# A change to a kernel

A Trainium2 kernel in Tile. Each change is traced through the code before it is run; then its result is given, and at the end why.

## The inputs

From the reference program:

~~~python
kernel_name = 'mk_adaln_d2_jaxref_r4_f5d11f'
~~~

The reference program's inputs, by name, type and shape:

~~~text
L0_attn_x: float32 [8, 512, 256]
L0_attn_norm_w: float32 [256]
L0_attn_Wq: float32 [256, 256]
L0_attn_Wk: float32 [256, 256]
L0_attn_Wv: float32 [256, 256]
L0_attn_Wqf: float32 [16, 16]
L0_attn_Wkf: float32 [16, 16]
L0_attn_Wout: float32 [512, 256]
L0_ffn_W_r: float32 [256, 256]
L0_ffn_W_k: float32 [256, 256]
L0_ffn_W_v: float32 [256, 256]
L0_ffn_mu_r: float32 [256]
L0_ffn_mu_k: float32 [256]
L0_c: float32 [8, 256]
L0_wmod: float32 [256, 1536]
L1_attn_w_qkv: float32 [256, 768]
L1_attn_w_proj: float32 [256, 256]
L1_attn_b_proj: float32 [256]
L1_ffn_w1_w: float32 [1024, 256]
L1_ffn_w1_s: float32 [1024]
L1_ffn_w2_w: float32 [1024, 256]
L1_ffn_w2_s: float32 [1024]
L1_ffn_h1_w: float32 [1024, 1024]
L1_ffn_h1_s: float32 [1024]
L1_ffn_h2_w: float32 [1024, 1024]
L1_ffn_h2_s: float32 [1024]
L1_ffn_w3_w: float32 [256, 1024]
L1_ffn_w3_s: float32 [256]
L1_c: float32 [8, 256]
L1_wmod: float32 [256, 1536]
~~~

## The kernel

This version passes the check below. Parts that the changes do not touch are left out, as marked.

~~~python
from contextlib import ExitStack
import concourse.bass as bass
import concourse.tile as tile
from concourse import mybir
from concourse.masks import make_identity
from concourse._compat import with_exitstack
FP = mybir.dt.float32
BF = mybir.dt.bfloat16
FR = mybir.dt.float32r
I32 = mybir.dt.int32
AF = mybir.ActivationFunctionType
ALU = mybir.AluOpType
AX = mybir.AxisListType
PSUM = bass.MemoryType.PSUM
P = 128
B, T, D = 8, 512, 256
H, HD = 16, 16
NTB = T // P
NC = D // P
NG = 4
DH = 1024
NF = DH // P
WIN = 64
BIG = 3.0e38
def bcast(ap, shape, axis):
    return ap.unsqueeze(axis).to_broadcast(list(shape))
@with_exitstack
def adaln_two_layers_kernel(ctx: ExitStack, tc: tile.TileContext, t, out):
    nc = tc.nc
    const = ctx.enter_context(tc.tile_pool(name="const", bufs=1))
    def load(pool, name, shape, src, eng=None):
        dst = pool.tile(list(shape), FP, name=name, tag=name)
        (eng or nc.sync).dma_start(out=dst, in_=src)
        return dst
    ini = ExitStack()
    ipool = ini.enter_context(tc.tile_pool(name="ini", bufs=1, side="right"))
# ... lines 37 to 42 left out
    ident = const.tile([P, P], FP, name="ident", tag="ident")
    make_identity(nc, ident)
    eps5 = const.tile([P, 1], FP, name="eps5", tag="eps5")
    nc.vector.memset(eps5, 1e-5)
    eps6 = const.tile([P, 1], FP, name="eps6", tag="eps6")
    nc.vector.memset(eps6, 1e-6)
    one = const.tile([P, 1], FP, name="one", tag="one")
    nc.vector.memset(one, 1.0)
    half = const.tile([P, 2], FP, name="half", tag="half")
# ... lines 52 to 55 left out
    mod = ipool.tile([B, 6, D], FP, name="mod", tag="mod")
    dram = ctx.enter_context(tc.tile_pool(name="dram", bufs=1, space=bass.MemoryType.DRAM))
    mod_dram = dram.tile([B, 6, D], FP, name="mod_dram", tag="mod_dram")
    modf = const.tile([P, 6, NC, B], FP, name="modf", tag="modf")
    with tc.tile_pool(name="ps_ini", bufs=4, space=PSUM) as psi:
        def clamp(dst, src):
            neg = ipool.tile([B, D], FP, name="neg", tag="neg", bufs=2)
            sgn = ipool.tile([B, D], FP, name="sgn", tag="sgn", bufs=2)
            val = ipool.tile([B, D], FP, name="val", tag="val", bufs=2)
            nc.vector.tensor_copy(val, src)
            nc.vector.tensor_scalar(neg, val, -1.0, 0.25, ALU.mult, ALU.max)
            nc.vector.tensor_tensor(neg, neg, val, ALU.max)
            nc.vector.tensor_scalar(sgn, val, 0.0, 2.0, ALU.is_ge, ALU.mult)
            nc.vector.scalar_tensor_tensor(dst, sgn, -1.0, neg, ALU.add, ALU.mult)
        sT = []
        for layer in range(2):
            s = ipool.tile([P, NC, B], FP, name=f"s{layer}", tag=f"s{layer}")
            nc.scalar.activation(s, c_sb[layer], AF.Silu)
            sT.append(s)
        def rows(layer, v):
            ps = psi.tile([P, 512], FP, name="psi", tag="psi")
            for k in range(NC):
                nc.tensor.matmul(
                    ps[:B, :D],
                    sT[layer][:, k, :],
                    wm_sb[layer][:, k, v * D : (v + 1) * D],
                    start=(k == 0),
                    stop=(k == NC - 1),
                )
            return ps[:B, :D]
# ... lines 86 to 89 left out
        psf = psi.tile([P, 512], FP, name="psf", tag="psf", bufs=1)
# ... lines 91 to 105 left out
    x_mid = dram.tile([B, T, D], FP, name="x_mid", tag="x_mid")
    def layernorm(pool, x, bufs=2):
        st = pool.tile([P, NTB, 6], FP, name="st", tag="st", bufs=2)
        mv = pool.tile([P, NTB, 2], FP, name="mv", tag="mv", bufs=2)
        sd = pool.tile([P, NTB], FP, name="sd", tag="sd", bufs=2)
        rstd = pool.tile([P, NTB], FP, name="rstd", tag="rstd", bufs=2)
        xn = pool.tile([P, NTB, D], FP, name="xn", tag="xn", bufs=bufs)
# ... lines 113 to 122 left out
    def transposed(psum, src, put):
        for c in range(NC):
            ps = psum.tile([P, T], FP, name="mm", tag="mm")
            for j in range(NTB):
                nc.tensor.transpose(ps[:, j * P : (j + 1) * P], src[:, j, c * P : (c + 1) * P], ident)
            put(c, ps)
    def project(psum, w, col, src):
        ps = psum.tile([P, T], FP, name="mm", tag="mm")
        n = w.shape[1]
        for k in range(n):
            nc.tensor.matmul(
                ps, w[:, k, col : col + P], src[:, k, :T], start=(k == 0), stop=(k == n - 1)
            )
        return ps
    def project_rows(psum, src, w, put, col=0):
        n = w.shape[1]
        for j in range(0, NTB, 2):
            ps = psum.tile([P, 2, D], FP, name="mm", tag="mm")
# ... lines 141 to 150 left out
    def mod_rows(pool, b, first, n, bufs=2):
        bc = pool.tile([P, n, D], FP, name="bc", tag="bc", bufs=bufs)
        nc.sync.dma_start(out=bc, in_=mod_dram[b, first : first + n, :].partition_broadcast(P))
        return bc
    with ExitStack() as lctx:
        wp = lctx.enter_context(tc.tile_pool(name="w0", bufs=1))
        tok = lctx.enter_context(tc.tile_pool(name="tok0", bufs=1))
        fm = lctx.enter_context(tc.tile_pool(name="fm0", bufs=1))
        atp = lctx.enter_context(tc.tile_pool(name="at0", bufs=2))
        sc = lctx.enter_context(tc.tile_pool(name="sc0", bufs=3, space=PSUM))
        mm = lctx.enter_context(tc.tile_pool(name="mm0", bufs=2, space=PSUM))
        only0 = ExitStack()
        rp = only0.enter_context(tc.tile_pool(name="only0", bufs=1, side="right"))
        def weight(name, n=NC, cols=D):
            return load(rp, name, [P, n, cols], t[name].rearrange("(k p) n -> p k n", p=P))
        wqkv0 = wp.tile([P, NC, 3 * D], FP, name="wqkv", tag="wqkv")
# ... lines 167 to 179 left out
        wqk = wp.tile([P, P], FP, name="wqk", tag="wqk")
        wT = [rp.tile([P, P], FP, name=f"wT{i}", tag=f"wT{i}") for i in range(2)]
        ps = mm.tile([P, T], FP, name="mm", tag="mm")
# ... lines 183 to 187 left out
        wmask = rp.tile([P, 2, P], FP, name="wmask", tag="wmask")
# ... lines 189 to 200 left out
        hot = wp.tile([P, 2], FP, name="hot", tag="hot")
        for e in range(2):
            nc.vector.tensor_reduce(hot[:, e : e + 1], ident[:, 16 * (1 - e) :: 32], AX.X, ALU.add)
        hot2 = wp.tile([P, 2], FP, name="hot2", tag="hot2")
        nc.vector.tensor_scalar(hot2, hot, 2.0, None, ALU.mult)
        maxima = wp.tile([P, 8, P + 16], FP, name="maxima", tag="maxima")
        nc.gpsimd.memset(maxima, 0.0)
        vones = [wp.tile([P, NTB, H, 32], FP, name=f"vo{i}", tag=f"vo{i}") for i in range(2)]
        vswap = [rp.tile([P, NTB, H // 2, 32], FP, name=f"vs{i}", tag=f"vs{i}") for i in range(2)]
# ... lines 210 to 213 left out
        def when(time, what):
            plan.append((min(time, END0) + STEP0 * max(time - END0, 0.0), len(plan), what))
        def when1(time, what):
            slow = min(max(time, 0.0), END1)
            plan.append((20 * B + 0.6 + slow + STEP1 * (time - slow), len(plan), what))
        xs0, hTs, ready, ats, aws, sums, rows = {}, {}, {}, {}, {}, {}, {}
        def root(held, var, add):
            held["r"] = tok.tile([P, NTB], FP, name="rr", tag="rr", bufs=4)
            nc.scalar.activation(held["r"], var, AF.Ln, bias=add)
            nc.scalar.activation(held["r"], held["r"], AF.Exp, scale=-0.5)
        def better(held, var, add):
            r, v = held["r"], tok.tile([P, NTB], FP, name="rt", tag="rt", bufs=2)
            nc.vector.scalar_tensor_tensor(v, var, add, r, ALU.add, ALU.mult)
            nc.vector.tensor_tensor(v, v, r, ALU.mult)
            nc.vector.tensor_scalar(v, v, -0.5, 1.5, ALU.mult, ALU.add)
            nc.vector.tensor_tensor(r, r, v, ALU.mult)
        def normed(when, x, first, at_root, last, name, by_act=True):
            held = {}
            def stats(j):
                if j == 0:
                    held["st"] = tok.tile([P, NTB, 6], FP, name="st", tag="st", bufs=2)
                    held["mv"] = tok.tile([P, NTB, 2], FP, name="mv", tag="mv", bufs=2)
                nc.vector.bn_stats(held["st"][:, j, :], x()[:, j, :])
                nc.vector.bn_aggr(held["mv"][:, j, :], held["st"][:, j, :])
            def spread():
                better(held, held["mv"][:, :, 1], 1e-5)
                off = held["off"] = tok.tile([P, NTB], FP, name="off", tag="off", bufs=2)
                nc.vector.scalar_tensor_tensor(off, held["mv"][:, :, 0], -1.0, held["r"], ALU.mult, ALU.mult)
            def norm(j):
                if j == 0:
                    held["x"] = tok.tile([P, NTB, D], FP, name=name, tag=name)
                dst, src = held["x"][:, j, :], x()[:, j, :]
                r, off = held["r"][:, j : j + 1], held["off"][:, j : j + 1]
                if by_act:
                    nc.scalar.activation(dst, src, AF.Identity, bias=off, scale=r)
                else:
                    nc.vector.tensor_scalar(dst, src, r, off, ALU.mult, ALU.add)
# ... lines 251 to 256 left out
        def prepare(b):
            t0 = 20 * b
            held = {}
            def fetch():
                xs0[b] = tok.tile([P, NTB, D], FP, name="x", tag="x", bufs=4)
                nc.sync.dma_start(out=xs0[b], in_=t["L0_attn_x"][b].rearrange("(j p) d -> p j d", p=P))
                held["bc"] = mod_rows(rp, b, 0, 3, 1)
# ... lines 264 to 273 left out
            def modulated(i):
                h, x = ln["x"], xs0[b]
                if i < 2:
                    nc.gpsimd.tensor_tensor(h, h, row(i), (ALU.mult, ALU.add)[i])
                elif i == 2:
                    nc.gpsimd.tensor_tensor(h, h, row(2), ALU.mult)
                else:
                    nc.gpsimd.tensor_tensor(x, x, h, ALU.add)
            for i, at in enumerate((-16.5, -15.8, -11.9, -11.2)):
                when(t0 + at, lambda i=i: modulated(i))
            rms = {}
            def squares(j):
                if j == 0:
                    rms["ss"] = tok.tile([P, NTB], FP, name="ss", tag="ss", bufs=2)
                junk = tok.tile([P, T], BF, name="junk", tag="junk", bufs=2)[:, :D]
                nc.vector.tensor_tensor_reduce(
                    junk, ln["x"][:, j, :], ln["x"][:, j, :], 1.0 / D, 0.0, ALU.mult, ALU.add, rms["ss"][:, j : j + 1]
                )
            def scaled():
                held["hr"] = tok.tile([P, NTB, D], FP, name="hr", tag="hr")
                nc.gpsimd.tensor_tensor(held["hr"], ln["x"], bcast(rms["r"], [P, NTB, D], 2), ALU.mult)
            for j in range(NTB):
                when(t0 - 14.4 + 0.15 * j, lambda j=j: squares(j))
# ... lines 297 to 299 left out
            def by_features(c):
                ps = held["hT", c] = mm.tile([P, T], FP, name="mm", tag="mm")
                for j in range(NTB):
                    nc.tensor.transpose(ps[:, j * P : (j + 1) * P], held["hr"][:, j, c * P : (c + 1) * P], ident)
            def kept_features(c):
                if c == 0:
                    hTs[b] = fm.tile([P, NC, T], FP, name="hT", tag="hT")
                nc.scalar.copy(hTs[b][:, c, :], held.pop(("hT", c)))
# ... lines 308 to 310 left out
            def projected(c, which):
                if which == "m":
                    ps = mm.tile([P, T], FP, name="mm", tag="mm")
                    nc.tensor.matmul(ps, wqk, held["q", c], start=True, stop=True)
                else:
                    ps = project(mm, wq if which == "q" else wk, c * P, hTs[b])
                held[which, c, "ps"] = ps
            def whole(c):
                held["q", c] = tok.tile([P, T], FP, name="qf", tag="flat", bufs=2)
                nc.vector.tensor_copy(held["q", c], held["q", c, "ps"])
            def apart(c, which, e):
                if e == 0:
                    ready[b, c, which] = fm.tile(
# ... lines 324 to 342 left out
            def values_of(j):
                ps = held["v", j] = mm.tile([P, 2, D], FP, name="mm", tag="mm")
                for i in range(2):
                    for k in range(NC):
                        nc.tensor.matmul(
                            ps[:, i, :],
                            hTs[b][:, k, (j + i) * P : (j + i + 1) * P],
                            wv[:, k, :],
                            start=(k == 0),
                            stop=(k == NC - 1),
                        )
            def kept_values(j, e):
                vo, vs = vones[b % 2], vswap[b % 2]
                if e is None:
                    nc.scalar.copy(
                        vo[:, j : j + 2, :, 0:HD], held["v", j].rearrange("p j (h d) -> p j h d", d=HD)
                    )
                else:
                    here, there = slice(64 * e, 64 * e + 64), slice(64 - 64 * e, 128 - 64 * e)
                    src = vo[there, j : j + 2].rearrange("p j (q e) d -> p j q e d", e=2)
                    nc.vector.tensor_copy(vs[here, j : j + 2, :, 0:HD], src[:, :, :, e, 0:HD])
# ... lines 364 to 367 left out
        def lin_scores(m, e, bank, p, ps):
# ... lines 369 to 381 left out
            def post():
                at = ats[m, e, bank, p] = atp.tile(
                    [P, 2, T - P * min(bank, 1)], FP, name="at", tag=f"at{bank}", bufs=4 - bank
                )
                nc.scalar.activation(at, ps[:, :, :o], AF.Square, scale=0.5)
                for o0 in ((0,), (0,), (0, 256))[bank]:
                    d = at[:, :, o0 : o0 + P]
                    nc.gpsimd.affine_select(
                        out=d, in_=d, pattern=[[0, 2], [1, P]], compare_op=ALU.is_ge, fill=0.0,
                        base=0, channel_multiplier=-1,
                    )
            return mats, [post]
        def win_scores(m, h, p, ps):
            q, k = ready[m // 2, m % 2, "q"], ready[m // 2, m % 2, "k"]
            mats, posts = [], []
            for ii in range(4):
# ... lines 398 to 409 left out
                for i in range(2):
                    def post(i=i, ii=ii, blk=4 * h + ii):
                        junk = tok.tile([P, T], BF, name="junk", tag="junk", bufs=2)[:, :P]
                        col = 64 * p + 32 * i + 16
                        nc.vector.tensor_tensor_reduce(
                            junk, ps[:, i, ii * P : (ii + 1) * P], wmask[:, int(blk > 0), :], -1.0, BIG,
                            ALU.add, ALU.min, maxima[:, blk, col : col + 1],
                        )
                    posts.append(post)
            return mats, posts
        def shifted(m, e):
            b, c = m // 2, m % 2
            ps = sums["A", e] = mm.tile([P, T], FP, name="mm", tag="mm")
            here = slice(64 * e, 64 * e + 64)
            for i in range(8):
                nc.tensor.transpose(
                    ps[:, 64 * i : 64 * i + 64], maxima[here, i, 16 * e : 16 * e + P], ident[here, here]
                )
        def kept_shifted(m, e):
            qs = ready[m, "qs", e] = fm.tile([P, T], FP, name="qs", tag="qs", bufs=2)
            nc.vector.tensor_tensor(qs, sums["A", e], ready[m // 2, m % 2, "q"][:, e, :], ALU.add)
        def win_weights(m, h, p, ps):
# ... lines 432 to 446 left out
            def post():
                at = aws[m, h, p] = rp.tile([P, 2, T], FP, name="aw", tag="aw", bufs=4)
                n = T if h == 0 else T - 64
                nc.scalar.activation(at[:, :, :n], ps[:, :, :n], AF.Exp, scale=0.25)
                for e in range(2):
# ... lines 452 to 457 left out
                    for d, sign in cuts:
                        nc.gpsimd.affine_select(
                            out=d, in_=d, pattern=[[0, d.shape[1]], [sign, 64]], compare_op=ALU.is_ge, fill=0.0,
                            base=0, channel_multiplier=-sign,
# ... lines 462 to 464 left out
        def step(s):
            m, i = divmod(s, 10)
            todo = []
            if i in (0, 2, 4, 5, 7, 9):
                if m < 2 * B:
                    e, bank = divmod((0, 2, 4, 5, 7, 9).index(i), 3)
                    for p in range(2):
                        todo.append(lin_scores(m, e, bank, p, sc.tile([P, 2, T], FP, name="sc", tag="sc")))
            else:
                h, p = divmod((1, 3, 6, 8).index(i), 2)
                if m > 0:
                    todo.append(win_weights(m - 1, h, 1 - p, sc.tile([P, 2, T], FP, name="sc", tag="sc")))
                if m < 2 * B:
                    todo.append(win_scores(m, h, p, sc.tile([P, 2, T], FP, name="sc", tag="sc")))
# ... lines 479 to 486 left out
        def finish_step(s, i):
            for f in held_posts[s][i]:
                f()
        def lin_values(m, e):
            b, c = divmod(m, 2)
            sums[m, e] = mm.tile([P, T], FP, name="mm", tag="mm")
# ... lines 493 to 502 left out
        def win_values(m):
            b, c = divmod(m, 2)
            for e in range(2):
                sums[m, 2 + e] = mm.tile([P, T], FP, name="mm", tag="mm")
# ... lines 507 to 524 left out
        def kept_sums(m, i):
            ys = tok.tile([P, T], FP, name="ys", tag="ys", bufs=3)
            nc.scalar.copy(ys, sums[m, i])
            sums[m, i] = ys
        def by_tokens(m, i):
            ps = mm.tile([P, NTB, NG, 32], FP, name="mm", tag="mm")
            for j in range(NTB):
                nc.tensor.transpose(ps[:, j].rearrange("p g d -> p (g d)"), sums[m, i][:, j * P : (j + 1) * P], ident)
            sums[m, i] = ps
        def normalized(m, i):
            b, c = divmod(m, 2)
            e, n = i % 2, 2 * (i // 2) + c
            if e == 0:
                rows[b, n] = tok.tile([P, NTB, P], FP, name="rows", tag="rows", bufs=2)
            ps = sums.pop((m, i))
            rz = tok.tile([P, NTB, NG], FP, name="rz", tag="rz", bufs=2)
# ... lines 541 to 551 left out
        def finish(b):
            t0 = 20 * b
            held = {}
            def scaled_weights(i):
                bc = rp.tile([P, 1, D], FP, name="br", tag="br")
                nc.sync.dma_start(out=bc, in_=mod_dram[b, 2 + i : 3 + i, :].partition_broadcast(P))
                w, n = ((wout, 4), (wfv, 2))[i]
                held["w", i] = rp.tile([P, n, D], FP, name=f"ws{i}", tag=("xr", "ws1")[i])
                nc.gpsimd.tensor_tensor(held["w", i], w, bcast(bc[:, 0, :], [P, n, D], 1), ALU.mult)
            when(t0 + 26.0, lambda: scaled_weights(0))
            when(t0 + 41.2, lambda: scaled_weights(1))
            def features(c):
                ps = held["c", c] = mm.tile([P, T], FP, name="mm", tag="mm")
                for j in range(NTB):
                    nc.tensor.transpose(ps[:, j * P : (j + 1) * P], rows[b, c][:, j, :], ident)
            def kept_features(c):
                held["cat", c] = (rp if c else fm).tile([P, T], FP, name=f"cat{c}", tag=f"cat{c}", bufs=1 if c else 2)
                nc.scalar.copy(held["cat", c], held.pop(("c", c)))
            for c, at in enumerate((13.95, 23.95, 24.4, 34.4)):
                when(t0 + at, lambda c=c: features(c))
                when(t0 + at + 0.15, lambda c=c: kept_features(c))
            def token_product(key, w, n, src, j, i):
                if i == 0:
                    held[key] = mm.tile([P, 2, D], FP, name="mm", tag="mm")
                for k in range(n):
                    nc.tensor.matmul(
                        held[key][:, i, :],
                        src(k)[:, (j + i) * P : (j + i + 1) * P],
                        w[:, k, :],
                        start=(k == 0),
                        stop=(k == n - 1),
                    )
            def added(j):
                x = xs0[b]
                nc.vector.tensor_tensor(x[:, j : j + 2, :], x[:, j : j + 2, :], held.pop("o"), ALU.add)
# ... lines 587 to 590 left out
            ln = normed(
# ... lines 592 to 594 left out
                t0 + 36.5,
                [t0 + 37.4 + 0.15 * j for j in range(NTB)],
# ... lines 597 to 599 left out
            def by_features(c):
                ps = held["hT", c] = mm.tile([P, T], FP, name="mm", tag="mm")
                for j in range(NTB):
                    nc.tensor.transpose(ps[:, j * P : (j + 1) * P], ln["x"][:, j, c * P : (c + 1) * P], ident)
            def modulated(c):
                if c == 0:
                    held["h"] = rp.tile([P, NC, T + 1], FP, name="hf", tag="hf")
                    nc.vector.memset(held["h"][:, :, 0:1], 0.0)
                nc.scalar.activation(
                    held["h"][:, c, 1:],
                    held.pop(("hT", c)),
                    AF.Identity,
                    bias=modf[:, 0, c, b : b + 1],
                    scale=modf[:, 1, c, b : b + 1],
                )
# ... lines 615 to 617 left out
            def mixed(i, c):
                h = held["h"]
                if i == 0:
                    held["df"] = rp.tile([P, NC, T], FP, name="df", tag="df")
                    nc.gpsimd.tensor_tensor(held["df"], h[:, :, 1:], h[:, :, :T], ALU.subtract)
                    return
                name, mu = (None, ("xk", muk), ("xr", mur))[i]
                if c == 0:
                    held[name] = rp.tile([P, NC, T], FP, name=name, tag=name)
                nc.vector.scalar_tensor_tensor(
                    held[name][:, c, :], held["df"][:, c, :], mu[:, c : c + 1], h[:, c, :T], ALU.mult, ALU.add
                )
# ... lines 630 to 632 left out
            def keys(c):
                held["k", c] = project(mm, wfk, c * P, held["xk"])
            def squared(c):
                if c == 0:
                    held["ka"] = rp.tile([P, NC, T], FP, name="ka", tag="df")
                ps = held.pop(("k", c))
                if b < B - 1:
                    relu = tok.tile([P, T], FP, name="relu", tag="rot")
                else:
                    relu = rp.tile([P, 2, T], FP, name="relu", tag="aw", bufs=4)[:, 0, :]
                nc.scalar.activation(relu, ps, AF.Relu)
                nc.vector.tensor_tensor(held["ka"][:, c, :], ps, relu, ALU.mult)
# ... lines 645 to 647 left out
            def gate(j):
                if j == 0:
                    held["rg"] = rp.tile([P, NTB, D], FP, name="rg", tag="xk")
                nc.scalar.activation(held["rg"][:, j : j + 2, :], held.pop("r"), AF.Exp, scale=-1.0)
            def gate_of(i):
                if i == 0:
                    nc.scalar.activation(held["rg"], held["rg"], AF.Ln, bias=one)
                else:
                    nc.scalar.activation(held["rg"], held["rg"], AF.Exp, scale=-1.0)
# ... lines 657 to 662 left out
            def out_of(j, i):
                x = xs0[b]
                if i == 0:
                    r = held["rg"][:, j : j + 2, :]
                    nc.vector.tensor_tensor(r, r, held.pop("o"), ALU.mult)
                else:
                    nc.gpsimd.tensor_tensor(
                        x[:, j : j + 2, :], x[:, j : j + 2, :], held["rg"][:, j : j + 2, :], ALU.add
                    )
                    if j == 2:
                        nc.sync.dma_start(out=x_mid[b].rearrange("(j p) d -> p j d", p=P), in_=x)
# ... lines 674 to 700 left out
        def bring(i):
            if i == 0:
                got1["wqkv"] = wp.tile([P, NC, 3 * D], FP, name="wqkv", tag="wqkv")
                nc.sync.dma_start(out=got1["wqkv"], in_=t["L1_attn_w_qkv"].rearrange("(k p) n -> p k n", p=P))
            elif i == 1:
                got1["rope"] = fm.tile([P, 2, T], FP, name="rope", tag="qm", bufs=2)
                nc.sync.dma_start(out=got1["rope"][:, 0, :], in_=t["rope_cos"])
                nc.sync.dma_start(out=got1["rope"][:, 1, :], in_=t["rope_sin"])
            elif i == 2:
                cmask = got1["cmask"] = fm.tile([P, T], FP, name="cmask", tag="cat0", bufs=2)
                nc.gpsimd.memset(cmask, 0.0)
                diag = cmask[:, T - P : T]
                nc.gpsimd.affine_select(
                    out=diag, in_=diag, pattern=[[-1, P]], compare_op=ALU.is_ge, fill=-4e9, base=0, channel_multiplier=1
                )
            elif i == 3:
                home = [rp.tile([P, 2, T], FP, name="home", tag="aw", bufs=4) for _ in range(2)]
                got1["wproj"], wps[0] = (home[0][:, i, :].rearrange("p (k n) -> p k n", k=NC) for i in range(2))
                got1["bproj"], got1["bc"] = (home[1][:, 0, i * D : (i + 1) * D] for i in range(2))
                nc.sync.dma_start(out=got1["wproj"], in_=w_proj)
                nc.sync.dma_start(out=got1["bproj"], in_=t["L1_attn_b_proj"].partition_broadcast(P))
                nc.sync.dma_start(out=got1["bc"], in_=mod_dram[0, 4, :].partition_broadcast(P))
            else:
                only0.close()
                fpool = ctx.enter_context(tc.tile_pool(name="ffn_w", bufs=1, side="right"))
                lp = got1["lp"] = only1.enter_context(tc.tile_pool(name="only1", bufs=1, side="right"))
                got1["wproj"] = load(lp, "wproj", [P, NC, D], w_proj)
                got1["bproj"] = load(lp, "bproj", [P, D], t["L1_attn_b_proj"].partition_broadcast(P))
                for name, n, cols in (("w1T", NC, DH), ("w2T", NC, DH), ("w3T", NF, D)):
                    dst = full[name] = fpool.tile([P, n, cols], FR, name=name, tag=name)
                    nc.gpsimd.dma_start(out=dst, in_=t[name].rearrange("(k p) n -> p k n", p=P))
                for name in ("w1_s_cols", "w2_s_cols", "h1_s_cols", "h2_s_cols"):
                    full[name] = load(fpool, name, [P, NF], t[name])
                full["w3_s"] = load(fpool, "w3_s", [P, D], t["L1_ffn_w3_s"].partition_broadcast(P))
                full["x0"] = fpool.tile([P, NTB, D], FP, name="x0", tag="x0")
                full["low"] = fpool.tile([P, 22], FP, name="low", tag="low")
                full["flag"] = fpool.tile([1, 1], I32, name="flag", tag="flag")
        w_proj = t["L1_attn_w_proj"].rearrange("(k p) n -> p k n", p=P)
        only1, full = ExitStack(), {}
        for i, at in enumerate((146.2, 150.0, 157.0, 171.5)):
            when(at, lambda i=i: bring(i))
        when1(48.2, lambda: bring(4))
        raws = [
            t[name].rearrange("(m k p) n -> m p k n", p=P, k=1024 // cols)[m]
            for name, cols, ms in (("w1T", DH, 2), ("w2T", DH, 2), ("w3T", D, 2), ("h1T", DH, 8), ("h2T", DH, 8))
            for m in range(ms)
        ]
        def look(m):
            raw = looks[m] = got1["lp"].tile([P, 1024], FP, name="raw", tag="raw")
            nc.sync.dma_start(out=raw.rearrange("p (k n) -> p k n", k=raws[m].shape[1]), in_=raws[m])
        def low_bits(m, i):
            bits = looks[m].bitcast(I32)
            if i == 0:
                nc.vector.tensor_single_scalar(bits, bits, 0xFFF, ALU.bitwise_and)
            else:
                nc.vector.tensor_reduce(full["low"][:, m : m + 1], bits, AX.X, ALU.max)
        looks = {}
        def looked():
            worst = got1["lp"].tile([P, 1], FP, name="worst", tag="worst")
            nc.vector.tensor_reduce(worst, full["low"], AX.X, ALU.max)
            ps = mm.tile([P, T], FP, name="mm", tag="mm")
            nc.tensor.matmul(ps[0:1, 0:1], one, worst, start=True, stop=True)
            nc.vector.tensor_scalar(full["flag"], ps[0:1, 0:1], 1.0, None, ALU.min)
        swap = [i + 8 if i % 16 < 8 else i - 8 for i in range(32)]
        xs1, hT1, ready1, qss, ats1, yss, rows1, wps = {}, {}, {}, {}, {}, {}, {}, {}
        def prepare1(b):
            t0 = 24 * b
            def fetch():
                xs1[b] = tok.tile([P, NTB, D], FP, name="x", tag="x", bufs=4)
                nc.gpsimd.dma_start(out=xs1[b], in_=x_mid[b].rearrange("(j p) d -> p j d", p=P))
            early = ((135.5, (138.7, 0.3), 139.75, (142.15, 0.4)), (153.0, (160.6, 1.0), 164.6, (165.2, 0.3)))
            usual = (t0 - 37.0, (t0 - 33.6, 1.0), t0 - 29.4, (t0 - 28.6, 0.6))
            if b == 3:
                usual = (t0 - 35.6, (t0 - 32.4, 0.6), *usual[2:])
            begin, (first, more), at_root, (last, apart_) = (early + (usual,))[min(b, 2)]
            in_time = when if b < 2 else when1
            in_time(begin, fetch)
            ln = normed(
# ... lines 779 to 786 left out
            def fold(i):
                if i == 0:
                    held["bc"] = mod_rows(got1["lp"], b, 4, 1, 1)[:, 0, :] if b else got1["bc"]
                    if b:
                        wps[b] = got1["lp"].tile([P, NC, D], FP, name="wps", tag="wps", bufs=2)
                elif i == 1:
                    bc = held["bc"]
                    nc.gpsimd.tensor_tensor(wps[b], got1["wproj"], bcast(bc, [P, NC, D], 1), ALU.mult)
                    nc.gpsimd.tensor_tensor(bc, bc, got1["bproj"], ALU.mult)
                else:
                    h = xs1[b][:, 2 * i - 4 : 2 * i - 2, :]
                    nc.gpsimd.tensor_tensor(h, h, bcast(held["bc"], [P, 2, D], 1), ALU.add)
            at = (31.0, 49.0)[b] if b < 2 else t0 + 6.5
            for i in range(4):
                when1(at + (0.0, 3.0, 4.0, 5.0)[i], lambda i=i: fold(i))
            def by_features(c):
                ps = mm.tile([P, T], FP, name="mm", tag="mm")
                for j in range(NTB):
                    nc.tensor.transpose(ps[:, j * P : (j + 1) * P], ln["x"][:, j, c * P : (c + 1) * P], ident)
                held["hT", c] = ps
            def modulated(c):
                if c == 0:
                    home = (fm, "qm", 2) if b == 1 else ((fm, "hT", 1), (tok, "hr", 1))[b % 2]
                    hT1[b] = home[0].tile([P, NC, T], FP, name="hT", tag=home[1], bufs=home[2])
                nc.scalar.activation(
                    hT1[b][:, c, :],
                    held.pop(("hT", c)),
                    AF.Identity,
                    bias=modf[:, 2, c, b : b + 1],
                    scale=modf[:, 3, c, b : b + 1],
                )
            for c, at in enumerate(((148.38, 149.4), (166.45, 168.9), (t0 - 24.55, t0 - 18.55))[min(b, 2)]):
                in_time(at, lambda c=c: by_features(c))
                in_time(at + (0.12 if b == 0 else 0.45), lambda c=c: modulated(c))
            def rotation(c, which, in_time, at, then, turn, last):
                got = {}
                def projected(k):
                    if k == 0:
                        got["ps"] = mm.tile([P, T], FP, name="mm", tag="mm")
                    col = (D if which == "k" else 0) + c * P
                    nc.tensor.matmul(
                        got["ps"], got1["wqkv"][:, k, col : col + P], hT1[b][:, k, :], start=(k == 0), stop=(k == NC - 1)
                    )
                def copied():
                    got["flat"] = tok.tile([P, T], FP, name="flat", tag="flat", bufs=2)
                    nc.scalar.copy(got["flat"], got["ps"])
                def swapped():
                    got["rot"] = tok.tile([P, T], FP, name="rot", tag="rot")
                    nc.vector.stream_shuffle(got["rot"], got["flat"], swap)
                def rotated(i):
                    flat, rot = got["flat"], got["rot"]
                    dst, m1, op = ((rot, got1["rope"][:, 1, :], ALU.mult), (flat, got1["rope"][:, 0, :], ALU.mult), (flat, rot, ALU.add))[i]
                    nc.gpsimd.tensor_tensor(dst, dst, m1, op)
                def apart(e):
                    if e == 0:
                        ready1[b, c, which] = fm.tile(
                            [P, 2, T], FP, name=which, tag="q" + which, bufs=3 if which == "k" else 2
                        )
                    nc.scalar.activation(
                        ready1[b, c, which][:, e, :],
                        got["flat"],
                        AF.Identity,
                        bias=hot[:, e : e + 1] if which == "k" else 0.0,
                        scale=half[:, e : e + 1],
                    )
                for k in range(NC):
                    in_time(at[k], lambda k=k: projected(k))
                in_time(then, copied)
                in_time(turn[0], swapped)
                for i in range(3):
                    in_time(turn[1 + i], lambda i=i: rotated(i))
                for e in range(2):
                    in_time(last[e], lambda e=e: apart(e))
            for c, which, at, begin, then, turn, last in (
                (0, "k", -11.55, 152.50, 153.0, (153.3, 153.6, 154.2, 154.8), (156.0, 156.3)),
                (0, "q", -8.55, 153.50, 154.1, (155.0, 155.4, 156.0, 156.6), (157.9, 158.2)),
                (1, "k", 0.45, 156.70, 157.2, (157.5, 158.0, 158.6, 159.2), (160.3, 160.8)),
                (1, "q", 3.45, 157.70, 158.3, (159.9, 160.2, 160.8, 161.4), (162.2, 162.7)),
            ):
                if b == 0:
                    rotation(c, which, when, (begin, begin), then, turn, last)
                else:
                    at += t0
                    turn = [at + i for i in (2.1, 2.4, 3.3, 4.2)]
                    near = b == 1 and at < 30.0
                    rotation(c, which, when1, (at, at + (0.05 if near else 1)), at + (0.5 if near else 1.6), turn, (at + 5.3, at + 6.1))
            def values_of(j, i):
                if i == 0:
                    held["v"] = mm.tile([P, 2, D], FP, name="mm", tag="mm")
                for k in range(NC):
                    nc.tensor.matmul(
                        held["v"][:, i, :],
                        hT1[b][:, k, (j + i) * P : (j + i + 1) * P],
                        got1["wqkv"][:, k, 2 * D : 3 * D],
                        start=(k == 0),
                        stop=(k == NC - 1),
                    )
            def kept_values(j):
                ps = held.pop("v")
                nc.scalar.copy(vones[b % 2][:, j : j + 2, :, 0:HD], ps.rearrange("p j (h d) -> p j h d", d=HD))
            for j, at in ((0, t0 + 6.45), (2, t0 + 9.45)):
                if b == 0:
                    at = (6.7, 8.7)[j // 2]
                for i in range(2):
                    when1(at + (i if b > 1 else 0.05), lambda j=j, i=i: values_of(j, i))
                when1(at + (1.6 if b > 1 else 0.45), lambda j=j: kept_values(j))
        def scores(n, step):
            b, c, e = units[n]
            bank, gs = step // 2, ((0, 1), (2, 3))[step % 2]
            q, k = ready1[b, c, "q"], ready1[b, c, "k"]
            ps = sc.tile([P, 2, T], FP, name="sc", tag="sc")
            o, mats, posts = 0, [], []
            for qb in ((3,), (2,), (1, 0))[bank]:
                m = (qb + 1) * P
                for i, g in enumerate(gs):
                    r = slice(32 * g, 32 * g + 32)
                    def mat(i=i, r=r, qb=qb, m=m, o=o):
                        nc.tensor.matmul(
                            ps[:, i, o : o + m],
                            q[r, e, qb * P : (qb + 1) * P],
                            k[r, e, :m],
                            start=True,
                            stop=True,
                        )
                    def post(i=i, g=g, qb=qb, m=m, o=o):
                        col = 32 * g + 16
                        junk = tok.tile([P, T], BF, name="junk", tag="junk", bufs=2)
# ... lines 914 to 928 left out
        def shifted1(n):
            b, c, e = units[n]
            ps = mm.tile([P, T], FP, name="mm", tag="mm")
            for qb in range(NTB):
                nc.tensor.transpose(
                    ps[:, qb * P : (qb + 1) * P], maxima[:, NTB * e + qb, 16 * e : 16 * e + P], ident
                )
            held_sh[n] = ps
        def kept_shifted1(n):
            b, c, e = units[n]
            qss[n] = fm.tile([P, T], FP, name="qs", tag="qs", bufs=2)
            nc.vector.tensor_tensor(qss[n], held_sh.pop(n), ready1[b, c, "q"][:, e, :], ALU.add)
        def weights(n, step):
# ... lines 942 to 945 left out
            ps = sc.tile([P, 2, T], FP, name="sc", tag="sc")
            o, mats = 0, []
            for kb in kbs:
                m = T - kb * P
                for i, g in enumerate(gs):
                    r = slice(32 * g, 32 * g + 32)
                    def mat(i=i, r=r, kb=kb, m=m, o=o):
                        nc.tensor.matmul(
                            ps[:, i, o : o + m], k[r, e, kb * P : (kb + 1) * P], qs[r, kb * P : T], start=True, stop=True
                        )
                    mats.append(mat)
                o += m
            def post(o=o):
                at = ats1[n, bank, gs[0] // 2] = atp.tile(
# ... lines 960 to 962 left out
                for o0 in ((0,), (0,), (0, 256))[bank]:
                    d = at[:, :, o0 : o0 + P]
                    nc.gpsimd.affine_select(
                        out=d,
                        in_=d,
# ... lines 968 to 974 left out
        def values(n):
            b, c, e = units[n]
            yss[n] = mm.tile([P, T], FP, name="mm", tag="mm")
# ... lines 978 to 987 left out
        def kept_sums1(n):
            ys = tok.tile([P, T], FP, name="ys", tag="ys", bufs=3)
            nc.scalar.copy(ys, yss[n])
            yss[n] = ys
        def by_tokens1(n):
            ps = mm.tile([P, NTB, NG, 32], FP, name="mm", tag="mm")
            for j in range(NTB):
                nc.tensor.transpose(ps[:, j].rearrange("p g d -> p (g d)"), yss[n][:, j * P : (j + 1) * P], ident)
            yss[n] = ps
        def normalized1(n):
            b, c, e = units[n]
            if e == 0:
                rows1[b, c] = tok.tile([P, NTB, P], FP, name="rows", tag="rows", bufs=2)
            ps = yss.pop(n)
            rz = tok.tile([P, NTB, NG], FP, name="rz", tag="rz", bufs=2)
# ... lines 1003 to 1009 left out
        def project_out(b):
            t0 = 24 * b
            held = {}
            def features(c):
                if c == 0:
                    if b == 0:
                        got1["aT"] = fm.tile([P, NC, T], FP, name="aT", tag="qm", bufs=2)
                ps = held["a"] = mm.tile([P, T], FP, name="mm", tag="mm")
                for j in range(NTB):
                    nc.tensor.transpose(ps[:, j * P : (j + 1) * P], rows1[b, c][:, j, :], ident)
            def kept_features(c):
                nc.scalar.copy(got1["aT"][:, c, :], held.pop("a"))
            for c in range(NC):
                when1(t0 + 35.45 + 6 * c, lambda c=c: features(c))
                when1(t0 + 35.9 + 6 * c, lambda c=c: kept_features(c))
            def out_of(j, i):
                if i == 0:
                    held["o"] = mm.tile([P, 2, D], FP, name="mm", tag="mm")
                for k in range(NC):
                    nc.tensor.matmul(
                        held["o"][:, i, :],
                        got1["aT"][:, k, (j + i) * P : (j + i + 1) * P],
                        wps[b][:, k, :],
                        start=(k == 0),
                        stop=(k == NC - 1),
                    )
            def added(j):
                x = xs1[b]
                nc.vector.tensor_tensor(x[:, j : j + 2, :], x[:, j : j + 2, :], held.pop("o"), ALU.add)
                if j == 2:
                    nc.sync.dma_start(out=x_mid[b].rearrange("(j p) d -> p j d", p=P), in_=x)
            for j, at in ((0, 42.45), (2, 45.45)):
                for i in range(2):
                    when1(t0 + at + i, lambda j=j, i=i: out_of(j, i))
                when1(t0 + at + 1.6, lambda j=j: added(j))
        units = [(b, c, e) for b in range(B) for c in range(NC) for e in range(2)]
        LAG = 8
        def step1(s):
            todo = []
            if 0 <= s - LAG < 6 * len(units):
                todo.append(weights((s - LAG) // 6, s % 6))
            if s < 6 * len(units):
                todo.append(scores(s // 6, s % 6))
            for i in range(0, 4, 2):
                for mats, _ in todo:
                    for m in mats[i : i + 2]:
                        m()
            held_posts1[s] = [p for _, posts in todo for p in posts]
        held_posts1 = {}
        def finish_step1(s):
            for p in held_posts1.pop(s):
                p()
        for s in range(6 * len(units) + LAG):
            when1(s, lambda s=s: step1(s))
            when1(s + 0.3, lambda s=s: finish_step1(s))
        for n in range(len(units)):
            when1(6 * n + (6.5 if n else 7.5), lambda n=n: shifted1(n))
            when1(6 * n + (6.7 if n else 7.7), lambda n=n: kept_shifted1(n))
            when1(6 * n + 14.45, lambda n=n: values(n))
            when1(6 * n + 15.2, lambda n=n: kept_sums1(n))
            when1(6 * n + 17.5, lambda n=n: by_tokens1(n))
            when1(6 * n + 17.8, lambda n=n: normalized1(n))
        for b in range(B):
            prepare1(b)
            project_out(b)
            for m in range(3 * b, min(3 * b + 3, len(raws))):
                at = 50 + 6 * m
                when1(at, lambda m=m: look(m))
                for i in range(2):
                    when1(at + 5.6 + i, lambda m=m, i=i: low_bits(m, i))
        when1(24 * 3, lambda: nc.gpsimd.dma_start(out=full["x0"], in_=x_mid[0].rearrange("(j p) d -> p j d", p=P)))
        when1(24 * B + 2, looked)
        tc.keep_in_program_order(nc.scalar.preload_act_table_set("natural_log_exp_and_others"))
        with tc.manual_schedule():
# ... lines 1084 to 1086 left out
    def feed_forward(exact):
        with ExitStack() as fctx:
            hp = fctx.enter_context(tc.tile_pool(name=f"hw{exact}", bufs=1 if exact else 3))
            gp = fctx.enter_context(tc.tile_pool(name=f"g2{exact}", bufs=2))
            tok = fctx.enter_context(tc.tile_pool(name=f"tok2{exact}", bufs=1))
            mm = fctx.enter_context(tc.tile_pool(name=f"mm2{exact}", bufs=8, space=PSUM))
            if exact:
                h1 = hp.tile([P, NF, DH], FR, name="h1", tag="h1")
                h2 = hp.tile([P, NF, DH], FR, name="h2", tag="h2")
                for dst, name in ((h1, "h1T"), (h2, "h2T")):
                    src = t[name].rearrange("(k p) n -> p k n", p=P)
                    for k in range(NF):
                        nc.gpsimd.dma_start(out=dst[:, k, :], in_=src[:, k, :])
                full.update(h1T=h1, h2T=h2)
            def split(hi, lo, src):
                nc.vector.tensor_copy(hi, src)
                nc.vector.tensor_tensor(lo, src, hi.bitcast(FP), ALU.subtract)
            def halves(name, pool, n):
                if not exact:
                    whole = pool.tile([P, n, T], FP, name=name, tag=name[0])
                    return [whole], lambda k: whole[:, k, :], lambda k: None
                parts = [pool.tile([P, n, T], FR, name=name + e, tag=name[0] + e) for e in "hl"]
                held = {}
                def row(k):
                    held[k] = tok.tile([P, T], FP, name="row", tag="row", bufs=3)
                    return held[k]
                return parts, row, lambda k: split(parts[0][:, k, :], parts[1][:, k, :], held.pop(k))
            def times(name, n, col, parts):
                ps = mm.tile([P, T], FP, name="mm", tag="mm")
                if exact:
                    w, col = full[name], col
                else:
                    w = hp.tile([P, n, P], FP, name="ws", tag="ws" + str(n))
# ... lines 1120 to 1123 left out
                for k in range(n):
                    for i, part in enumerate(parts):
                        nc.tensor.matmul(
                            ps,
# ... lines 1128 to 1133 left out
            if exact:
                w3s = full["w3T"]
            else:
                w3s = load(hp, "w3g", [P, NF, D], t["w3T"].rearrange("(k p) n -> p k n", p=P))
            xs = {0: full["x0"]}
            xns = [layernorm(tok, xs[0], 1)]
            for b in range(B):
                x = xs.pop(b)
                if b + 1 < B:
                    xs[b + 1] = tok.tile([P, NTB, D], FP, name="x", tag="x", bufs=2)
                    nc.sync.dma_start(out=xs[b + 1], in_=x_mid[b + 1].rearrange("(j p) d -> p j d", p=P))
                bc = mod_rows(tok, b, 5, 1, 1)
                gb = bc[:, 0, :]
                nc.vector.tensor_tensor(gb, gb, full["w3_s"], ALU.mult)
                hn = xns.pop(0)
                h, row, done = halves("hT", tok, NC)
                def put_h(c, ps):
                    nc.vector.tensor_scalar(
                        row(c),
                        ps,
                        modf[:, 5, c, b : b + 1],
                        modf[:, 4, c, b : b + 1],
                        ALU.mult,
                        ALU.add,
                    )
                    done(c)
                transposed(mm, hn, put_h)
                g1, row, done = halves("g1", gp, NF)
                for f in range(NF):
                    pa = times("w1T", NC, f * P, h)
                    pb = times("w2T", NC, f * P, h)
                    sg = tok.tile([P, T], FP, name="sg", tag="sg")
                    nc.scalar.activation(sg, pa, AF.Silu, scale=full["w1_s_cols"][:, f : f + 1])
                    nc.vector.scalar_tensor_tensor(row(f), pb, full["w2_s_cols"][:, f : f + 1], sg, ALU.mult, ALU.mult)
                    done(f)
                g2, row, done = halves("g2", gp, NF)
                for f in range(NF):
                    ps = times("h1T", NF, f * P, g1)
                    nc.scalar.activation(row(f), ps, AF.Gelu, scale=full["h1_s_cols"][:, f : f + 1])
                    done(f)
                if b + 1 < B:
                    xns.append(layernorm(tok, xs[b + 1], 1))
                g3, row, done = halves("g3", gp, NF)
                for f in range(NF):
                    ps = times("h2T", NF, f * P, g2)
                    nc.scalar.activation(row(f), ps, AF.Gelu, scale=full["h2_s_cols"][:, f : f + 1])
                    done(f)
                for j in range(0, NTB, 2):
                    ps = mm.tile([P, 2, D], FP, name="mm", tag="mm")
# ... lines 1183 to 1192 left out
                    tmp = tok.tile([P, 2, D], FP, name="tmp", tag="row", bufs=3)
# ... lines 1194 to 1204 left out
def _layout(inputs):
    import numpy as np
    a = {k: np.asarray(v) for k, v in inputs.items()}
    cols = lambda v: v.reshape(-1, P).T
    def blocks(w):
        m = np.zeros((P, P), w.dtype)
        for i in range(0, P, HD):
            m[i : i + HD, i : i + HD] = w
        return m
# ... lines 1214 to 1216 left out
    cos = np.tile(np.concatenate([cos, cos]), (P // HD, 1)).astype(np.float32)
    sin = np.tile(np.concatenate([-sin, sin]), (P // HD, 1)).astype(np.float32)
# ... lines 1219 to 1247 left out
def kernel(**inputs):
# ... lines 1249 to 1253 left out
    for name, v in _layout(inputs).items():
        arrays[f"in_{name}_dram"] = v
        aps[name] = nc.dram_tensor(f"in_{name}_dram", v.shape, mybir.dt.from_np(v.dtype), kind="ExternalInput").ap()
    out = nc.dram_tensor("out_0_dram", (B, T, D), FP, kind="ExternalOutput").ap()
# ... lines 1258 to 1262 left out
~~~

## The check

Each version is built for the chip and then run in the instruction-level simulator with its race detector on. The run must end, and the outputs must be finite and agree with the reference within bounds. A version can fail by a data race, a semaphore race, a deadlock, NaN or inf, wrong values, a read of memory that it has not written, or a refusal by the build. The simulator fills memory that was never written with NaN and refuses most reads of bytes that still belong to an earlier tile. Tile gives a tile its slot at its first write; tiles of one tag take their slots in the order in which the code first writes them, while other ready work may be reordered; a deadlock over slots is found when the kernel is built.

## Change 1, to the kernel above

~~~diff
--- before.py
+++ after.py
@@ -592,8 +592,8 @@
                 when,
                 lambda: xs0[b],
                 [t0 + i for i in (35.6, 35.8, 36.28, 36.29)],
-                t0 + 36.5,
-                [t0 + 37.4 + 0.15 * j for j in range(NTB)],
+                t0 + (36.5 if b < B - 1 else 37.0),
+                [t0 + (37.4 if b < B - 1 else 37.6) + 0.15 * j for j in range(NTB)],
                 "hr",
                 b == B - 1,
             )
@@ -726,9 +726,8 @@
                 lp = got1["lp"] = only1.enter_context(tc.tile_pool(name="only1", bufs=1, side="right"))
                 got1["wproj"] = load(lp, "wproj", [P, NC, D], w_proj)
                 got1["bproj"] = load(lp, "bproj", [P, D], t["L1_attn_b_proj"].partition_broadcast(P))
-                for name, n, cols in (("w1T", NC, DH), ("w2T", NC, DH), ("w3T", NF, D)):
-                    dst = full[name] = fpool.tile([P, n, cols], FR, name=name, tag=name)
-                    nc.gpsimd.dma_start(out=dst, in_=t[name].rearrange("(k p) n -> p k n", p=P))
+                for i, (name, n, cols) in enumerate((("w1T", NC, DH), ("w2T", NC, DH), ("w3T", NF, D))):
+                    full[name] = fpool.tile([P, n, cols], FR, name=name, tag=name)
                 for name in ("w1_s_cols", "w2_s_cols", "h1_s_cols", "h2_s_cols"):
                     full[name] = load(fpool, name, [P, NF], t[name])
                 full["w3_s"] = load(fpool, "w3_s", [P, D], t["L1_ffn_w3_s"].partition_broadcast(P))
@@ -740,6 +739,11 @@
         for i, at in enumerate((146.2, 150.0, 157.0, 171.5)):
             when(at, lambda i=i: bring(i))
         when1(48.2, lambda: bring(4))
+        for i, name in enumerate(("w1T", "w2T", "w3T")):
+            when1(
+                62.9 + 6 * i,
+                lambda name=name: nc.gpsimd.dma_start(out=full[name], in_=t[name].rearrange("(k p) n -> p k n", p=P)),
+            )
         raws = [
             t[name].rearrange("(m k p) n -> m p k n", p=P, k=1024 // cols)[m]
             for name, cols, ms in (("w1T", DH, 2), ("w2T", DH, 2), ("w3T", D, 2), ("h1T", DH, 8), ("h2T", DH, 8))
@@ -798,7 +802,7 @@
                     nc.gpsimd.tensor_tensor(h, h, bcast(held["bc"], [P, 2, D], 1), ALU.add)
             at = (31.0, 49.0)[b] if b < 2 else t0 + 6.5
             for i in range(4):
-                when1(at + (0.0, 3.0, 4.0, 5.0)[i], lambda i=i: fold(i))
+                when1(at + (0.0, 9.0, 10.0, 11.0)[i] if b == 1 else at + (0.0, 3.0, 4.0, 5.0)[i], lambda i=i: fold(i))
             def by_features(c):
                 ps = mm.tile([P, T], FP, name="mm", tag="mm")
                 for j in range(NTB):
@@ -860,8 +864,8 @@
             for c, which, at, begin, then, turn, last in (
                 (0, "k", -11.55, 152.50, 153.0, (153.3, 153.6, 154.2, 154.8), (156.0, 156.3)),
                 (0, "q", -8.55, 153.50, 154.1, (155.0, 155.4, 156.0, 156.6), (157.9, 158.2)),
-                (1, "k", 0.45, 156.70, 157.2, (157.5, 158.0, 158.6, 159.2), (160.3, 160.8)),
-                (1, "q", 3.45, 157.70, 158.3, (159.9, 160.2, 160.8, 161.4), (162.2, 162.7)),
+                (1, "k", 0.45, 156.70, 157.2, (157.5, 158.0, 158.6, 159.2), (161.3, 162.3)),
+                (1, "q", 3.45, 157.70, 158.3, (159.9, 160.2, 160.8, 161.4), (163.3, 164.3)),
             ):
                 if b == 0:
                     rotation(c, which, when, (begin, begin), then, turn, last)
~~~

### Trace

1. The diff, in order.
 - `normed` call in `finish`: for b = 7 the root time goes from t0+36.5 to t0+37.0 and the norm times from t0+37.4+0.15j to t0+37.6+0.15j. Tags written: "rr", "rt", "off", "hr".
 - `bring(4)`: the three FR weight tiles w1T, w2T, w3T are created without their DMAs. A loop variable `i` is added.
 - New `when1` entries at 62.9, 68.9, 74.9 issue those DMAs from the gpsimd queue.
 - `fold` for b = 1: offsets 0, 3, 4, 5 become 0, 9, 10, 11. Tags "bc" (bufs 1) and "wps" (bufs 2) in pool `lp`, and `xs1[1]`.
 - `rotation` for b = 0, c = 1: the `apart` times move to 161.3/162.3 (k) and 163.3/164.3 (q). Tags "flat", "qk", "qq".

2. The b = 7 norm shift. With t0 = 140, the root moves to 177.0 and the norms run at 177.6, 177.75, 177.9, 178.05. The last stats time is 176.29, so the statistics still precede the root. The times at which `spread` and `by_features` are planned lie in left-out lines (251-256 and 615-617), so whether a transpose is planned before its norm cannot be settled here.

3. Weight DMAs. Is `full[name]` set when the lambda runs? `when1(48.2, lambda: bring(4))` precedes 62.9, and `when1` grows with time, provided STEP1 (left out) is positive. The default `name=name` binds each name separately, and `t` and `full` are in scope. The new `i` inside `bring` overwrites the parameter only after the last test on it, and nothing later in that branch reads it. The readers are `w3s = full["w3T"]` and `w, col = full[name], col`, both in `feed_forward`, which needs `full["flag"]` from `looked` at 194. The float32-to-float32r cast stays on the gpsimd queue, where the Trainium skill's DMA page requires a casting DMA to be issued. All bytes of the three tiles are written before the readers are traced. Nothing fails here.

4. `apart` times for b = 0, c = 1. The writes at 161.3 to 164.3 keep `when` times; its scale beyond END0 is left out. The next "flat" tile, from b = 1, is copied at about when1(12.45+0.5), so the two "flat" slots are still read in time on the same unscaled reading. No inversion is visible.

5. `fold`, by hand. The base time is `(31.0, 49.0)[b] if b < 2 else t0 + 6.5`.
 - b = 1, before: 49, 52, 53, 54. After: 49, 58, 59, 60.
 - b = 2, t0 = 48, base 54.5, both versions: 54.5, 57.5, 58.5, 59.5.
 - b = 3, base 78.5: far away.
 Previously all four b = 1 calls ended at 54, just before b = 2 began at 54.5. Now they interleave: 49 (b1 f0), 54.5 (b2 f0), 57.5 (b2 f1), 58 (b1 f1), 58.5 (b2 f2), 59 (b1 f2), 59.5 (b2 f3), 60 (b1 f3).

6. Does the interleaving matter for "bc"? `mod_rows(got1["lp"], b, 4, 1, 1)` passes bufs = 1 and creates tag "bc" in `lp`. At 49 the DMA fills bc of b = 1 in the only slot. At 54.5 the DMA for bc of b = 2 is its first write and needs the same slot. That slot is released only after every later accessor of b = 1's bc, namely:
 - `tensor_tensor(wps[b], got1["wproj"], bcast(bc, ...))` and `tensor_tensor(bc, bc, got1["bproj"], ...)` at 58;
 - `tensor_tensor(h, h, bcast(held["bc"], ...))` at 59 and 60.
 So the sync DMA waits for Pool work planned at 60. That wait alone is not yet a cycle, since the DMA and these operations sit on different queues.

7. Does anything on Pool before 58 wait for that DMA? At 57.5, `fold(1)` for b = 2 issues `nc.gpsimd.tensor_tensor(wps[2], got1["wproj"], bcast(bc, ...))`, which reads bc of b = 2. Pool reaches it before the b = 1 operations at 58, 59, 60. The chain is:
 - Pool op for wps[2] waits for the bc (b = 2) DMA;
 - that DMA waits for release of bc (b = 1);
 - that release waits for Pool ops for b = 1;
 - those stand behind the op for wps[2] in the Pool order.
 The plan runs under `tc.manual_schedule()`. In planned order this closes a cycle. The Trainium skill's PSUM page describes the GpSimd queue as strict FIFO, so the engine cannot step around the blocked op.

8. Could the builder escape by moving ready b = 1 work ahead of the blocked op? The tag "wps" has bufs = 2, and its first two tiles are `wps[1]` and `wps[2]`, created at 49 and 54.5. Their first writes come in code order as wps[2] at 57.5, then wps[1] at 58. Tiles of one tag keep the order of first writes, so wps[1] may not be written before wps[2]. Yet wps[2] needs bc of b = 2, which needs bc of b = 1 released, which needs the op that writes wps[1]. The second free "wps" slot does not help, because the obstacle is order and the single "bc" slot. The cycle stands with reordering too.

9. Could the two bc tiles be distinct storage? `held` is per b, so the Python handles differ, but pool, tag and bufs = 1 are shared, and `wps[0]` and bc for b = 0 live in `home`, outside `lp`. The slots are therefore exactly one for bc. b = 1 is its first occupant and b = 2 the second. Correctly ordered sharing would need b = 1's fold(3) before b = 2's fold(1), that is 60 before 57.5, which the plan contradicts. Any compression by `when1` above END1 with a positive STEP1 preserves the order.

10. Weighing. The weight DMAs and the `apart` shift show no fault; the norm shift depends partly on left-out lines. The b = 1 `fold` delay makes a certain circular wait over the "bc" slot, met at build time before any value is computed. The forecast is a deadlock found by the build.

Verdict before the run: it deadlocks (chance of passing: 4 in 100).

### Result

The version deadlocked.

~~~text
DeadlockException: Deadlock detected!
Tile bc_11542 (needed by I-11543, InstDMACopy from kernel.py::153) is waiting for a slot of tag 'bc' (without tag= or offset=, a tile's tag is its name) of pool 'only1' (bufs=1); all of that tag's slots are held by bc_11387.
If the tiles on a line above must be live at the same time, raise bufs= for their tag or give some of them another tag.
  line 1262, in kernel: with _tile.TileContext(nc) as tc:
~~~

## Trying a fix

Steps 5 to 7 found it: I-11543 is the `mod_rows` DMA filling bc_11542 for b = 2, and bc_11387, held in `only1` (bufs=1), is b = 1's. The repair must plan b = 2's folds after b = 1's ends at 60; b = 1's delay stays.

~~~diff
--- before.py
+++ after.py
@@ -801,5 +801,5 @@
                     h = xs1[b][:, 2 * i - 4 : 2 * i - 2, :]
                     nc.gpsimd.tensor_tensor(h, h, bcast(held["bc"], [P, 2, D], 1), ALU.add)
-            at = (31.0, 49.0)[b] if b < 2 else t0 + 6.5
+            at = (31.0, 49.0, 60.5)[b] if b < 3 else t0 + 6.5
             for i in range(4):
                 when1(at + (0.0, 9.0, 10.0, 11.0)[i] if b == 1 else at + (0.0, 3.0, 4.0, 5.0)[i], lambda i=i: fold(i))
~~~

The folds for b = 2 now run at 60.5, 63.5, 64.5 and 65.5, after b = 1's last at 60 and before b = 3 begins at 78.5. `wps[2]` is first read at 90.45, so the delay is harmless, and `wps[3]` at 81.5 follows the last read of `wps[1]` near 70.45. No storage is added. The remaining risk is a hidden fault in the later b = 7 norms, whose transposes are planned in left-out lines. Chance of passing: 87 in 100.

The patched version passed the check.

The run confirms that the deadlock is gone and that no fault shows behind it; the patched version was not run on a chip. The patch cures the fault for the check and keeps every hunk of the change. It gives up b = 2's earlier fold times, each now 6 later. "The repair must plan b = 2's folds after b = 1's" is too strong: by the rule below only b = 2's Pool operations, from its fold(1) on, need to come after 60, and neither that smaller move nor a second "bc" slot was tried. No run tested one hunk alone.

## Why change 1 failed

The rule comes from the code: with one slot of tag "bc", all readers of one batch's row must come, in Pool's planned order, before the first Pool operation that needs the next batch's row. The slot is handed over only when its last reader is done, and that reader cannot pass a blocked operation ahead of it. Before the change, b = 1's folds ended at 54, just before b = 2's began at 54.5.

On a chip. The build stops while the instructions are being ordered, so no program exists and nothing reaches a chip.

The trace in hindsight. No second fault was named by the trace, and none showed in the run. Steps 5 to 7 decided the case and hold. Step 8's argument from the order of "wps" first writes is not shown by the run, whose message names the tag "bc" alone. Step 2 stopped at left-out lines, steps 3 and 9 took the left-out STEP1 as positive, and step 4 read the plan times unscaled. The patched version keeps the b = 7 norm shift, the late weight DMAs and the later `apart` times and passes with all of them together, so those open doubts are settled for this check.

To carry over. When a planned time of one batch's work moves under a manual schedule, find for each tag the first writes that must wait for a slot held by an earlier tile (with `bufs=1`, the next tile's first write). Check that no reader or writer of the earlier tile stands, in its engine's order or through a chain of waits, behind work that waits for the new tile.
